# A change to a kernel

A Trainium2 kernel in raw Bass. Each change is traced through the code before it is run; then its result is given, and at the end why.

## The kernel

This version passes the check below. Parts that the changes do not touch are left out, as marked.

~~~python
import concourse.bass as bass
from concourse import mybir
F32 = mybir.dt.float32
F32R = mybir.dt.float32r
U8 = mybir.dt.uint8
ALU = mybir.AluOpType
ACT = mybir.ActivationFunctionType
AX = mybir.AxisListType
P = 128
EPS = 1e-5
FLT_MAX = 3.4028234663852886e38
HI, LO = 0, 1
PRODUCTS = ((HI, HI), (LO, HI), (HI, LO))
class Unit:
    def __init__(self, q, u):
        self.q, self.u = q, u
    def plus(self, d):
        return Unit(self.q + (self.u + d) // 2, (self.u + d) % 2)
    def slot(self):
        return (self.q % 2) * 2 + self.u
class Count:
    def __init__(self, nc, name, per, start=0):
        self.sem, self.per, self.start = nc.alloc_semaphore(name), per, start
    def after(self, unit, i):
        return unit.q * (2 * self.per) + (unit.u * self.per + self.start + i + 1)
    def wait(self, eng, unit, i):
        value = self.after(unit, i)
        if isinstance(value, int) and value <= self.start:
            return
        eng.wait_ge(self.sem, value)
class Tally:
    def __init__(self, nc, name, per):
        self.sem, self.per = nc.alloc_semaphore(name), per
    def wait(self, eng, block, i):
        value = block * self.per + (i + 1)
        if isinstance(value, int) and value <= 0:
            return
        eng.wait_ge(self.sem, value)
def build_block(nc, x, ctx, mask, qn_w, qn_b, cn_w, cn_b, n2_w, n2_b, q_w, kv_w, proj_w, proj_b,
                fc1_w, fc1_b, fc2_w, fc2_b, out):
    B, N, C = x.shape
    M = ctx.shape[1]
    HID = fc1_w.shape[1]
    H = 16
    D = C // H
    SCALE = D ** -0.5
    KT = C // P
    HG = P // D
    GM = HG * M
# ... lines 50 to 56 stand in the diff
    NB = B * N // TB
    JT = HID // P
    SETS = JT // 2
    assert B == 2 and N % UN == 0 and NU % 2 == 0 and NU >= 8 and NB >= 3 and SETS % 2 == 0 and NU == 16
    x_v = x.rearrange("b (n t p) c -> b p n t c", t=UT, p=P)
    mask_v = mask.rearrange("b (n t p) m -> b p n t m", t=UT, p=P)
    x2_dram = nc.dram_tensor("x2_scratch", [B * N, C], F32, kind="Internal").ap()
    x2_units = x2_dram.rearrange("(b n t p) c -> b p n t c", b=B, t=UT, p=P)
# ... lines 65 to 69 left out
    w2_scr = nc.dram_tensor("w2_scratch", [SETS, P, 4 * C], F32, kind="Internal").ap()
    base = 16512
    top = [base]
    def at(name, shape, dt, offset=None):
        size = 1 if dt is U8 else 4
        for s in shape[1:]:
            size *= s
        if offset is None:
            grain = 128 if size >= 1024 else 32
            offset = (top[0] + grain - 1) // grain * grain
            top[0] = offset + (size + 31) // 32 * 32
        return nc.alloc_sbuf_tensor_at(name, shape, dt, offset=offset)
    ident = at("ident", [P, P], F32)
# ... lines 83 to 86 left out
    region1 = top[0]
    wq = [at(f"wq{s}", [P, KT, C], F32R) for s in "hl"]
    xT = [at(f"xT{s}", [P, KT, UN], F32R) for s in "hl"]
    xhat = at("xhat", [P, UT, C], F32)
    kbd = [at(f"kbd{s}", [P, B, KT, GM], F32R) for s in "hl"]
    qT = [at(f"qT{s}", [P, KT, UN], F32R) for s in "hl"]
# ... lines 93 to 99 stand in the diff
    S1_at = top[0]
# ... lines 101 to 110 stand in the diff
    xr = at("xr", [P, 4, UT, C], F32)
    projb_at = top[0]
    projb = at("projb", [P, C], F32)
    S = [S0, S1]
# ... lines 115 to 118 left out
    assert xr_at % 128 == 0 and S0_at % 128 == 0 and PT_at % 128 == 0
    acc = [at(f"acc{t}", [P, C], F32) for t in range(BT - 3)]
    acc.append(at(f"acc{BT - 3}", [P, C], F32, offset=projb_at))
    acc += [at(f"acc{BT - 2 + i}", [P, C], F32, offset=xr_at + (2 * UT + i) * C * 4) for i in range(2)]
    fc2b = at("fc2b", [P, C], F32)
    region2 = top[0]
    kvw = at("kvw", [P, KT, 2 * C], F32)
    qraw = at("qraw", [P, KT, C], F32)
    praw = at("praw", [P, KT, C], F32)
    cx = at("cx", [P, B, C], F32)
    cxT = at("cxT", [P, KT, B, M], F32)
    rows = at("rows", [40, P], F32)
    cbn = at("cbn", [P, B, 6], F32)
    cmv = at("cmv", [P, B, 2], F32)
    cve = at("cve", [P, B], F32)
    crs = at("crs", [P, B], F32)
    end0 = top[0]
    top[0] = region2
    raw = at("raw", [P, KT, TB], F32)
    T1, T2, T4 = (at(f"T{i}", [P, 2, SB], F32) for i in (1, 2, 4))
    hring = [at(f"hring{i}", [P, C], F32) for i in range(2)]
    w1raw = at("w1raw", [P, 2, 2, 2 * P], F32)
    sums = at("sums", [P, 4, 2 * P], F32)
    ybuf_at = top[0]
# ... lines 143 to 147 left out
    end2 = top[0]
    assert end0 <= ybuf_at and end2 <= 229344, (end0, ybuf_at, end2)
    top[0] = ybuf_at
    nmax = at("nmax", [P, 2, UT, H], F32)
    esum = at("esum", [P, 2, UT, H], F32)
    rsum = at("rsum", [P, 2, UT, H], F32)
    top[0] = region1
    hop = [at(f"hop{i}", [P, 2, 2, SB], F32R) for i in range(7)]
    w2r = at("w2r", [P, 2, 2, 2, C], F32R)
    gT1_at = top[0]
    gT = [at("gT0", [P, 2, 2, TB], F32R, offset=PT_at), at("gT1", [P, 2, 2, TB], F32R)]
    assert top[0] >= S1_at
    w2raw = at("w2raw", [P, 2, C], F32)
    ybuf.append(at("ybuf3", [P, SB], F32))
    assert top[0] <= PT_at
    w1r = at("w1r", [P, 2, 7, 2, 2 * P], F32R, offset=S0_at)
    QNW, QNB, CNW, CNB, N2W, N2B, F1B = (4 * i for i in range(7))
    bank = [nc.alloc_psum_tensor(f"bank{i}", [P, 512], F32) for i in range(8)]
    bA, bS, bT, bV = bank[0:2], bank[2:4], bank[4:6], bank[6:8]
    bY, bX = bank[6:8], bank[4]
# ... lines 168 to 177 stand in the diff
    t_qbias, v_qbias, v_wscale, a_wq, v_wq, a_wp, v_wp = (sem(n) for n in ("t_qbias", "v_qbias", "v_wscale", "a_wq",
                                                                           "v_wq", "a_wp", "v_wp"))
    a_ctxT = sem("a_ctxT")
    d_qk = [sem(f"d_qw{k}") for k in range(KT)]
# ... lines 182 to 184 left out
    def count(name, per, start=0):
        return Count(nc, name, per, start)
    t_scores = count("t_scores", UT * KT)
    v_scores = count("v_scores", UT * KT, 2)
    v_max = count("v_max", UT)
    p_less = count("p_less", UT)
    a_exp = count("a_exp", UT)
# ... lines 192 to 202 stand in the diff
    a_xT = count("a_xT", UT)
    v_xT = count("v_xT", UT)
    t_q = count("t_q", UT, 1)
    a_q = count("a_q", UT)
    v_q = count("v_q", UT, 2)
    v_bn, v_mv, v_veps = count("v_bn", UT), count("v_mv", UT), count("v_veps", 1)
    p_rstd = count("p_rstd", 1)
    v_xhat = count("v_xhat", UT)
    p_projb = count("p_projb", UT)
    p_neg = count("p_neg", 1)
    counts1 = [v_scores, t_probT, a_probT, t_av, t_proj, v_res, t_q, v_q]
# ... lines 214 to 233 left out
    def f32(ap):
        return ap.bitcast(F32)
# ... lines 236 to 244 left out
    def pipeline(eng, step):
# ... lines 246 to 248 left out
        units(*LOOP, eng, lambda k: step(k, back=True, scores=True, front=True, norm=True))
        for n in range(LOOP[1], NU):
            step(static(n), back=True, scores=n + 1 < NU, front=n + 2 < NU, norm=n + 3 < NU,
                 norm2=NORM2.get(n), held=NORM2.get(n - 1), tail=n - (NU - 3) if n >= NU - 5 else None,
# ... lines 253 to 258 left out
    TILES = {1: (0, 1), 2: (2,), 3: (3, 4), 4: (5,), 5: (6, 7)}
    C_S4, C_S3, C_S2, C_S1, C_A11, C_A12, C_A22 = range(7)
    GROUPS = ((slice(C_A11, C_A22), w1raw[:, 0, :, :]), (slice(C_A22, 7), w1raw[:, 1, 1:2, :]),
              (slice(C_S1, C_A11), sums[:, C_S1:C_A11, :]), (slice(0, C_S1), sums[:, 0:C_S1, :]))
    FIRST, SECOND = slice(0, SB), slice(SB, TB)
# ... lines 264 to 267 left out
    M1, M2, M5, M6, M7, M3, M4 = range(7)
    MULS = ((C_A11, bank[0]), (C_A12, bank[1]), (C_S1, bank[2]), (C_S2, bank[3]), (C_S3, bank[5]), (C_S4, bank[0]),
            (C_A22, bank[1]))
    C11, U2, U3, U4, C12, C22, C21 = range(7)
    ADDS = ((0, M2, 1), (1, M6, 1), (2, M7, 1), (1, M5, 1), (1, M3, 1), (3, M5, 2), (2, M4, 2))
    GS = ((0, C11, 0, FIRST), (1, C12, 0, SECOND), (3, C22, 1, SECOND), (2, C21, 1, FIRST))
    def w2_in(s):
        return T1 if s == 0 else w2raw
    def w1_slot(s):
# ... lines 277 to 286 stand in the diff
        v = kbd[part][h * D:(h + 1) * D, :, 2 * h2:2 * h2 + 2, h * M:(h + 1) * M]
        return v.rearrange("p b g m -> p g b m")
    def key_psum(h2, h):
        return bank[4 + h2][h * D:(h + 1) * D, 0:2 * B * M].rearrange("p (g b m) -> p g b m", g=2, b=B)
# ... lines 291 to 293 left out
    def sync_program(sp):
# ... lines 295 to 300 left out
        sp.dma_start(cx[0:M, :, :], ctx.rearrange("b m c -> m b c")).then_inc(d_ctx, 16)
# ... lines 302 to 309 left out
        sp.dma_start(kvw[:, :, C:2 * C], kv_w[:, C:2 * C].rearrange("(k p) n -> p k n", p=P)).then_inc(d_vw, 16)
        sp.wait_ge(d_x[0], 16)
        load_x(static(2))
        sp.dma_start(praw[:, :, :], proj_w.rearrange("(k p) n -> p k n", p=P)).then_inc(d_pw, 16)
        sp.dma_start(projb[:, :], proj_b.rearrange("(a c) -> a c", a=1).to_broadcast([P, C])).then_inc(d_projb, 16)
        sp.wait_ge(d_x[1], 16)
        load_x(static(3))
# ... lines 317 to 322 stand in the diff
                         xr[:, bass.ds(k.slot(), 1), :, :]).then_inc(d_x2st, 16)
            if more:
                sp.wait_ge(d_x2st, k.q * 32 + (k.u * 16 + 16))
                load_x(k.plus(4))
                load_mask(k.plus(4))
# ... lines 328 to 331 left out
        def load_w1raw(s):
# ... lines 333 to 335 left out
            for half in range(2):
                sp.dma_start(w1raw[:, half, :, :].rearrange("p a (k n) -> p (a k) n", n=P),
                             fc1_v[s + half * SETS]).then_inc(d_w1raw, 16)
        def load_w2raw(s):
            if s == 0:
# ... lines 341 to 347 stand in the diff
                sp.dma_start(w2_in(s)[:, half, :], fc2_v[s + half * SETS]).then_inc(d_w2raw[s % 2], 16)
        def store_w1(s):
            v_w1.wait(sp, 0, 4 * s + 3)
            sp.dma_start(w1_scr[s], f32(w1r[:, w1_slot(s), :, :, :]).rearrange("p c d n -> p (c d n)")).then_inc(
# ... lines 352 to 367 left out
        def load_fc2b():
            sp.dma_start(fc2b[:, :], fc2_b.rearrange("(a c) -> a c", a=1).to_broadcast([P, C])).then_inc(d_fc2b, 16)
# ... lines 370 to 381 left out
        p_projb.wait(sp, last_unit, UT - 1)
# ... lines 383 to 390 left out
        step(last_unit, more=False)
        def block(b, before, first=False, last=False):
# ... lines 393 to 443 left out
    def gpsimd_program(pool):
        pool.memset(mhalf[:, :], -0.5).then_inc(p_half, 1)
        pool.memset(ident[:, :], 0.0).then_inc(p_ident, 1)
        pool.wait_ge(p_ident, 1)
        pool.affine_select(out=ident[:, :], in_=ident[:, :], compare_op=ALU.not_equal, fill=1.0, base=0,
                           pattern=[[-1, P]], channel_multiplier=1).then_inc(p_ident, 1)
        pool.memset(f32(kbd[LO][:, :, :, :]).rearrange("p a b c -> p (a b c)"), 0.0).then_inc(p_zkey, 1)
        pool.wait_ge(p_half, 1)
        def power(dst, src, n):
            return pool.tensor_tensor(dst, src, mhalf[0:n, 0:src.shape[1]], ALU.pow)
        def may_negate(n):
            pool.wait_ge(d_mask[n.u], n.q * 16 + 16)
            v_scores.wait(pool, n.plus(-2), UT * KT - 1)
# ... lines 457 to 459 left out
        def step(k, back=False, scores=False, front=False, norm=False, prep=None,
                 norm2=None, held=None, tail=None, bias=None):
# ... lines 462 to 464 left out
            def x_rstd():
                n = k.plus(3)
                v_veps.wait(pool, n, 0)
                v_xhat.wait(pool, n.plus(-1), UT - 1)
                power(rstd[:, :], veps[:, :], P).then_inc(p_rstd.sem, 1)
            def less_max(t):
                n = k.plus(1)
                v_max.wait(pool, n, t)
                v = S[n.u][:, t, :].rearrange("p (h m) -> p h m", h=H)
                pool.tensor_tensor(v, v, nmax[:, n.u, t, :].unsqueeze(2).to_broadcast([P, H, M]),
                                   ALU.add).then_inc(p_less.sem, 1)
            def probs(t):
                n = k.plus(1)
                v_rsum.wait(pool, n, t)
# ... lines 479 to 484 stand in the diff
                x_rstd()
# ... lines 486 to 491 stand in the diff
                return
            if prep == "scores":
                may_negate(k.plus(2))
                negative(k.plus(2))
# ... lines 496 to 502 left out
            if tail == -2:
                w1_sums(0)
            if tail == -1:
                hop_T(0, (0, 1))
            if tail == 0:
                hop_T(0, (2, 3))
            late = tail in (-2, -1, 0)
            if front:
                may_negate(k.plus(2))
            if back and not late and tail != 2:
                add_projb(k, 0)
            if front:
                negative(k.plus(2))
            if back and not late and tail != 2:
                add_projb(k, 1)
            if scores:
# ... lines 519 to 540 left out
        def w1_sums(s):
# ... lines 542 to 545 left out
            pool.tensor_tensor(sums[:, C_S3:C_S3 + 1, :], a11, a21, ALU.subtract).then_inc(p_sum.sem, 1)
            p_sum.wait(pool, 0, 4 * s)
            pool.tensor_tensor(sums[:, C_S2:C_S2 + 1, :], sums[:, C_S1:C_S1 + 1, :], a11,
                               ALU.subtract).then_inc(p_sum.sem, 1)
            p_sum.wait(pool, 0, 4 * s + 2)
            pool.tensor_tensor(sums[:, C_S4:C_S4 + 1, :], a12, sums[:, C_S2:C_S2 + 1, :],
                               ALU.subtract).then_inc(p_sum.sem, 1)
        def hop_T(b, which):
            if 0 in which:
# ... lines 555 to 557 left out
                pool.tensor_tensor(T1[:, :, :], B12, B11, ALU.subtract).then_inc(p_T.sem, 1)
            if 1 in which:
                pool.tensor_tensor(T3, B22, B12, ALU.subtract).then_inc(p_T.sem, 1)
            if 2 in which:
                p_T.wait(pool, b, 0)
                pool.tensor_tensor(T2[:, :, :], B22, T1[:, :, :], ALU.subtract).then_inc(p_T.sem, 1)
            if 3 in which:
                p_T.wait(pool, b, 2)
                pool.tensor_tensor(T4[:, :, :], B21, T2[:, :, :], ALU.subtract).then_inc(p_T.sem, 1)
        def w2_lo(s):
            a_w2.wait(pool, 0, s)
            pool.tensor_tensor(w2r[:, s % 2, :, LO, :], w2_in(s)[:, :, :], f32(w2r[:, s % 2, :, HI, :]),
                               ALU.subtract).then_inc(p_w2.sem, 1)
# ... lines 571 to 576 left out
        def block(b, before, first=False, last=False):
# ... lines 578 to 596 left out
    def scalar_program(act):
        for i in range(3, 7):
            load_row(act, i)
        act.dma_start(kvw[:, :, 0:C], kv_w[:, 0:C].rearrange("(k p) n -> p k n", p=P)).then_inc(d_kw, 16)
# ... lines 601 to 607 left out
        def q_row():
            act.wait_ge(t_qbias, 1)
            act.activation(qrow[0:1, :], bank[7][0:1, :], ACT.Copy, scale=SCALE).then_inc(a_qrow, 1)
        def wp_hi(k):
            if k == 0:
                act.wait_ge(d_pw, 16)
            act.activation(wp[HI][:, k, :], praw[:, k, :], ACT.Copy).then_inc(a_wp, 1)
        def values_out(b):
            act.wait_ge(t_vals, b + 1)
            act.activation(vtok[0:M, b, :], bank[6 + b][0:M, :], ACT.Copy).then_inc(a_vals, 1)
        act.wait_ge(p_half, 1)
        act.activation(qbias[:, :], mhalf[:, :], ACT.Copy)
        def ctxT_half():
            act.wait_ge(v_cols, 1)
            act.wait_ge(t_ctxT, 1)
            for k in range(KT):
                i = act.activation(cxT[:, k, 1, :], bank[3][:, k * M:(k + 1) * M], ACT.Identity,
                                   bias=cols[:, CNB + k:CNB + k + 1], scale=cols[:, CNW + k:CNW + k + 1])
            i.then_inc(a_ctxT, 1)
        def wq_hi(k):
            act.wait_ge(d_qk[k], 16)
            act.activation(wq[HI][:, k, :], qraw[:, k, :], ACT.Copy, scale=wscale[:, k:k + 1]).then_inc(a_wq, 1)
        def step(k, back=False, scores=False, front=False, norm=False, prep=None,
                 norm2=None, held=None, tail=None, bias=None):
            b, s, f = k, k.plus(1), k.plus(2)
            def x_hi(t):
                t_xT.wait(act, f, t)
                t_q.wait(act, f.plus(-1), UT - 1)
                act.activation(xT[HI][:, :, t * P:(t + 1) * P], bA[t][:, :].rearrange("p (k n) -> p k n", k=KT),
                               ACT.Copy).then_inc(a_xT.sem, 1)
            def q_hi(h):
                t_q.wait(act, f, h)
                for m in (2 * h, 2 * h + 1):
# ... lines 641 to 658 stand in the diff
                act.activation(v, v, ACT.Exp).then_inc(a_exp.sem, 1)
            if prep == "rows":
                return
            if prep == "q":
# ... lines 663 to 676 left out
                q_hi(0)
                q_hi(1)
                return
            if prep == "scores":
# ... lines 681 to 684 left out
                q_hi(0)
                exp_all(1)
                q_hi(1)
                values_out(1)
                return
            if front:
                x_hi(0)
                x_hi(1)
            if tail == 1:
                hop_hi(0, 0)
                hop_hi(0, 1)
# ... lines 696 to 732 stand in the diff
                w1_hi(0, 2)
                hop_hi(0, 3)
                w1_hi(0, 3)
            if tail == 2:
                hop_hi(0, 6)
# ... lines 738 to 740 left out
        def w1_hi(s, i):
            place, v = GROUPS[i]
            if i == 0:
                act.wait_ge(d_w1raw, 32 * (s + 1))
# ... lines 745 to 751 stand in the diff
            if i == 2:
                p_sum.wait(act, 0, 4 * s)
            if i == 3:
                p_sum.wait(act, 0, 4 * s + 3)
            act.activation(w1r[:, w1_slot(s), place, HI, :], v, ACT.Copy).then_inc(a_w1.sem, 1)
        def w2_hi(s):
# ... lines 758 to 761 left out
            act.activation(w2r[:, s % 2, :, HI, :], w2_in(s)[:, :, :], ACT.Copy).then_inc(a_w2.sem, 1)
        def h_raw(b, t):
# ... lines 764 to 766 left out
            bank_ = bA[0] if isinstance(b, int) and b == 0 else bX
            for k in range(KT):
                i = act.activation(raw[:, k, t * P:(t + 1) * P], bank_[:, k * P:(k + 1) * P], ACT.Identity,
                                   bias=cols[:, N2B + k:N2B + k + 1], scale=cols[:, N2W + k:N2W + k + 1])
            i.then_inc(a_raw.sem, 1)
        def hop_hi(b, i):
            if i == 0:
                a_raw.wait(act, b, BT - 1)
            if HOP_T[i] is not None:
                p_T.wait(act, b, HOP_T[i])
            if isinstance(b, int) and b == 0:
                if i == 0:
                    t_q.wait(act, last_unit, UT - 1)
                if i == 3:
                    t_scores.wait(act, last_unit, UT * KT - 1)
                if i == 6:
                    v_scores.wait(act, last_unit, UT * KT - 1)
            else:
                t_M.wait(act, b, i - 7)
            act.activation(hop[i][:, HI, :, :], HOPS[i], ACT.Copy).then_inc(a_hop.sem, 1)
        def m1_copy(b, s):
            t_M.wait(act, b, 7 * s + M1)
            v_glo.wait(act, b, 4 * (s - 1) + 1)
            act.activation(ybuf[1][:, :], bank[0][:, :], ACT.Copy).then_inc(a_cp.sem, 1)
        def gelu(b, s, i):
            n, add, half, v = GS[i]
# ... lines 793 to 799 left out
            act.activation(gT[s % 2][:, half, HI, v], y, ACT.Copy).then_inc(a_ghi.sem, 1)
        pipeline(act, step)
        def block(b, before, first=False, last=False):
            for s in range(SETS):
# ... lines 804 to 808 left out
                if first and s == 0:
                    t_proj.wait(act, last_unit, UT - 1)
# ... lines 811 to 836 left out
    def vector_program(dve):
        for c in counts1:
            dve.sem_inc(c.sem, c.start)
        dve.memset(f32(kbd[HI][:, :, :, :]).rearrange("p a b c -> p (a b c)"), 0.0).then_inc(v_zero, 1)
# ... lines 841 to 845 left out
        def ctx_variance():
# ... lines 847 to 851 left out
            dve.tensor_scalar(cve[0:M, :], cmv[0:M, :, 1], EPS, None, ALU.add).then_inc(v_cve, 1)
        def ctx_normed():
            dve.wait_ge(p_crs, 1)
# ... lines 855 to 863 left out
        def ctxT_half():
            dve.wait_ge(t_ctxT, 1)
            for k in range(KT):
                i = dve.tensor_scalar(cxT[:, k, 0, :], bank[2][:, k * M:(k + 1) * M],
                                      cols[:, CNW + k:CNW + k + 1], cols[:, CNB + k:CNB + k + 1], ALU.mult, ALU.add)
            i.then_inc(v_ctxT, 1)
        def wq_lo(k):
            dve.wait_ge(a_wq, k + 1)
            dve.scalar_tensor_tensor(out=wq[LO][:, k, :], in0=qraw[:, k, :], scalar=wscale[:, k:k + 1],
                                     in1=f32(wq[HI][:, k, :]), op0=ALU.mult, op1=ALU.subtract).then_inc(v_wq, 1)
# ... lines 874 to 876 left out
        def keys_lo(h2):
# ... lines 878 to 880 left out
            for h in range(HG):
                i = dve.tensor_tensor(key_block(LO, h2, h), key_psum(h2, h), f32(key_block(HI, h2, h)), ALU.subtract)
            i.then_inc(v_keys, 1)
        def proj_weights(tiles):
            for k in tiles:
                dve.wait_ge(a_wp, k + 1)
                dve.tensor_tensor(wp[LO][:, k, :], praw[:, k, :], f32(wp[HI][:, k, :]), ALU.subtract).then_inc(v_wp, 1)
        def step(k, back=False, scores=False, front=False, norm=False, prep=None,
                 norm2=None, held=None, tail=None, bias=None):
            b, s, f, n = k, k.plus(1), k.plus(2), k.plus(3)
            def masked(t, g_):
# ... lines 892 to 898 stand in the diff
                                  negm[:, s.u, t, :].unsqueeze(1).to_broadcast([P, HG, M]),
                                  ALU.add).then_inc(v_scores.sem, 1)
            def maximum(t):
                v_scores.wait(dve, s, (t + 1) * KT - 1)
                dve.tensor_reduce(nmax[:, s.u, t, :], S[s.u][:, t, :].rearrange("p (h m) -> p h m", h=H), AX.X,
                                  ALU.max, negate=True).then_inc(v_max.sem, 1)
            def x_lo(t):
                a_xT.wait(dve, f, t)
                v = slice(t * P, (t + 1) * P)
                dve.tensor_tensor(xT[LO][:, :, v], bA[t][:, :].rearrange("p (k n) -> p k n", k=KT),
                                  f32(xT[HI][:, :, v]), ALU.subtract).then_inc(v_xT.sem, 1)
            def q_lo(h):
                a_q.wait(dve, f, h)
                for m in (2 * h, 2 * h + 1):
                    i = dve.scalar_tensor_tensor(out=qT[LO][:, m, :], in0=bA[h][:, (m % 2) * UN:(m % 2 + 1) * UN],
# ... lines 914 to 923 stand in the diff
                                  ALU.add).then_inc(v_esum.sem, 1)
            def recip(t):
                v_esum.wait(dve, s, t)
                dve.reciprocal(rsum[:, s.u, t, :], esum[:, s.u, t, :]).then_inc(v_rsum.sem, 1)
            def stats(tiles=range(UT)):
                if tiles[0] == 0:
                    dve.wait_ge(d_x[n.u], n.q * 16 + 16)
                for t in tiles:
                    dve.bn_stats(bnst[:, t, :], xr[:, bass.ds(n.slot(), 1), t, :]).then_inc(v_bn.sem, 1)
            def variance():
                for t in range(UT):
# ... lines 935 to 943 stand in the diff
            def residual(t):
                t_proj.wait(dve, b, t)
                p_projb.wait(dve, b, t)
                v = xr[:, bass.ds(b.slot(), 1), t, :]
                dve.tensor_tensor(v, proj_bank(t, scores)[:, :].unsqueeze(1), v, ALU.add).then_inc(v_res.sem, 1)
# ... lines 949 to 958 left out
            if prep == "q":
                ctxT_half()
                n = f
                normed()
                n = k.plus(3)
# ... lines 964 to 984 left out
            if prep == "scores":
# ... lines 986 to 991 left out
                for g_ in range(KT):
                    masked(1, g_)
# ... lines 994 to 996 left out
                q_lo(0)
                exp_sum(1)
                recip(1)
                q_lo(1)
                return
            if scores:
                masked(0, 0)
                masked(0, 1)
            if front:
                x_lo(0)
                x_lo(1)
            if tail == 1:
                hop_lo(0, 0)
            if scores:
# ... lines 1011 to 1017 left out
            if scores:
                masked(1, 0)
                masked(1, 1)
# ... lines 1021 to 1026 stand in the diff
                variance()
# ... lines 1028 to 1061 stand in the diff
                y_add(0, 0, U2)
                hop_lo(0, 5)
            if scores:
                exp_sum(1)
                recip(1)
            if tail == 1:
                w1_lo(0, 0)
            if tail == 2:
                w1_lo(1, 0)
                w1_lo(1, 1)
            if back:
                residual(0)
            if tail == 1:
                hop_lo(0, 1)
            if tail == 2:
                hop_lo(0, 6)
            if back:
                residual(1)
            if tail == 1:
                w1_lo(0, 1)
                w1_lo(0, 2)
                hop_lo(0, 2)
        def w1_lo(s, i):
            place, v = GROUPS[i]
            a_w1.wait(dve, 0, 4 * s + i)
            dve.tensor_tensor(w1r[:, w1_slot(s), place, LO, :], v, f32(w1r[:, w1_slot(s), place, HI, :]),
                              ALU.subtract).then_inc(v_w1.sem, 1)
        def hop_lo(b, i):
            a_hop.wait(dve, b, i)
            dve.tensor_tensor(hop[i][:, LO, :, :], HOPS[i], f32(hop[i][:, HI, :, :]), ALU.subtract).then_inc(v_hop.sem, 1)
# ... lines 1092 to 1110 left out
        def g_lo(b, s, i):
            n, _, half, v = GS[i]
            a_ghi.wait(dve, b, 4 * s + i)
            dve.tensor_tensor(gT[s % 2][:, half, LO, v], ybuf[n][:, :], f32(gT[s % 2][:, half, HI, v]),
                              ALU.subtract).then_inc(v_glo.sem, 1)
# ... lines 1116 to 1121 left out
        def block(b, before, first=False, last=False):
# ... lines 1123 to 1127 left out
            for s in range(SETS):
                tiles = () if last else TILES.get(s, ())
# ... lines 1130 to 1163 left out
                if len(tiles) > 0:
                    h_stats(b + 1, tiles[0])
                    v_hbn.wait(dve, b + 1, tiles[0])
# ... lines 1167 to 1189 left out
                if len(tiles) > 1:
                    h_stats(b + 1, tiles[1])
                    v_hbn.wait(dve, b + 1, tiles[1])
# ... lines 1193 to 1215 left out
    def tensor_program(pe):
        pe.wait_ge(p_ident, 2)
# ... lines 1218 to 1222 left out
        pe.transpose(bank[7][:, 0:40], rows[:, :], ident[0:40, 0:40]).then_inc(t_cols, 1)
# ... lines 1224 to 1261 left out
        def step(k, back=False, scores=False, front=False, norm=False, prep=None,
                 norm2=None, held=None, tail=None, bias=None):
            b, s, f = k, k.plus(1), k.plus(2)
            def score(t, g_):
                i = t * KT + g_
# ... lines 1267 to 1271 left out
                if prep is None and i == 1:
                    v_res.wait(pe, k.plus(-1), 0)
                for n, (w, d) in enumerate(PRODUCTS):
                    mm = pe.matmul(s_bank(i, prep)[:, 0:GM], qT[d][:, g_, t * P:(t + 1) * P], kbd[w][:, s.u, g_, :],
                                   start=(n == 0), stop=(n == 2))
                mm.then_inc(t_scores.sem, 1)
            def x_T(t):
                v_xhat.wait(pe, f, t)
                v_q.wait(pe, f.plus(-1), t)
                if t == 0 and held is not None:
                    a_raw.wait(pe, 0, held)
                for c in range(KT):
                    mm = pe.transpose(bA[t][:, c * P:(c + 1) * P], xhat[:, t, c * P:(c + 1) * P], ident[:, :])
                mm.then_inc(t_xT.sem, 1)
            def q(m):
                if m == 0:
                    v_xT.wait(pe, f, UT - 1)
                n = 0
                for c in range(KT):
                    for w, d in PRODUCTS:
                        mm = pe.matmul(bA[m // 2][:, (m % 2) * UN:(m % 2 + 1) * UN], wq[w][:, c, m * P:(m + 1) * P],
                                       xT[d][:, c, :], start=(n == 0), stop=(n == 3 * KT - 1))
# ... lines 1294 to 1336 stand in the diff
            if prep == "q":
                ctx_T()
                q_bias(0)
                keys(0)
# ... lines 1341 to 1352 left out
            if prep == "scores":
# ... lines 1354 to 1361 left out
                for g_ in range(KT):
                    score(1, g_)
# ... lines 1364 to 1368 left out
            if scores and prep is None:
                score(0, 0)
                score(0, 1)
            if front and prep is None:
                x_T(0)
                x_T(1)
            if back:
# ... lines 1376 to 1381 stand in the diff
            if front:
                q(0)
            if scores and prep is None:
                score(1, 0)
# ... lines 1386 to 1415 stand in the diff
            if back:
                proj(0)
                proj(1)
        def mul(b, s, i, first=False):
            if s == 0:
                v_hop.wait(pe, b, i)
            if first:
                v_w1.wait(pe, 0, 4 * s + (0, 0, 2, 3, 3, 3, 3)[i])
            elif i == M1:
                pe.wait_ge(d_w1[w1_slot(s)], load_count(b, s))
            if first and s == 0:
                if i == M1:
                    v_q.wait(pe, last_unit, 0)
                elif i == M2:
                    v_q.wait(pe, last_unit, 1)
                elif i == M5:
                    v_scores.wait(pe, last_unit, UT * KT - 1)
# ... lines 1433 to 1439 stand in the diff
                v_c.wait(pe, b, 7 * (s - 1) + C21)
            elif i == M5:
                v_c.wait(pe, b, 7 * (s - 1) + C22)
            elif i == M6:
                v_c.wait(pe, b, 7 * (s - 1) + U2)
            elif i == M7:
                v_c.wait(pe, b, 7 * (s - 1) + U3)
            elif i == M3:
                a_cp.wait(pe, b, s)
            else:
                v_c.wait(pe, b, 7 * s + C11)
            c, bank_ = MULS[i]
            for kk in range(2):
                for n, (w, d) in enumerate(PRODUCTS):
                    mm = pe.matmul(bank_[:, :], w1r[:, w1_slot(s), c, w, kk * P:(kk + 1) * P], hop[i][:, d, kk, :],
                                   start=(kk == 0 and n == 0), stop=(kk == 1 and n == 2))
            mm.then_inc(t_M.sem, 1)
        def h_T(b, t):
            v_hhat.wait(pe, b, t)
            a_raw.wait(pe, b, t - 1)
            bank_ = bA[0] if isinstance(b, int) and b == 0 else bX
            for c in range(KT):
                mm = pe.transpose(bank_[:, c * P:(c + 1) * P], hring[t % 2][:, c * P:(c + 1) * P], ident[:, :])
            mm.then_inc(t_hT.sem, 1)
# ... lines 1464 to 1468 left out
        def fc2(b, s, t, first=False):
# ... lines 1470 to 1473 left out
            if first and s == 0 and t == 0:
                v_res.wait(pe, last_unit, UT - 1)
            v_acc.wait(pe, b, BT * s + t - 2)
            n = 0
            for j in range(2):
                for w, d in PRODUCTS:
                    mm = pe.matmul(bY[t % 2][:, :], gT[s % 2][:, j, d, t * P:(t + 1) * P], w2r[:, s % 2, j, w, :],
                                   start=(n == 0), stop=(n == 5))
                    n += 1
            mm.then_inc(t_fc2.sem, 1)
        pipeline(pe, step)
        def block(b, before, first=False, last=False):
# ... lines 1486 to 1490 left out
            for s in range(SETS):
                tiles = () if last else TILES.get(s, ())
# ... lines 1493 to 1517 left out
def kernel(**inputs):
# ... lines 1519 to 1523 left out
    for name in INPUTS:
        a = np.ascontiguousarray(inputs[name])
        arrays[f"in_{name}"] = a
        args.append(nc.dram_tensor(f"in_{name}", a.shape, mybir.dt.from_np(a.dtype), kind="ExternalInput").ap())
    args.append(nc.dram_tensor("out_0", inputs["x"].shape, F32, kind="ExternalOutput").ap())
    build_block(nc, *args)
    return run_bass_kernel_spmd(nc, [arrays], core_ids=[0]).results[0]["out_0"]
~~~

## The check

Each version is built for the chip and then run in the instruction-level simulator with its race detector on. The run must end, and the outputs must be finite and agree with the reference within bounds. A version can fail by a data race, a semaphore race, a deadlock, NaN or inf, wrong values, a read of memory that it has not written, or a refusal by the build. The simulator fills memory that was never written with NaN and refuses most reads of bytes that still belong to an earlier tile. The race detector takes semaphore waits and drains, with what follows from them, as order. Queue order serves between TensorE's matmuls and transposes, except in the row-tile case below; on another engine it does not order a compute instruction's write after an earlier compute instruction's read, whatever the distance. It also counts as data races, when nothing orders them, two engines on one PSUM bank and 32-partition quadrant, reads included; two matmuls from different row tiles of one tiling mode into one bank and quadrant; and two Pool instructions in which different Q7 cores both read or both write the same 16 partitions, the cores being counted from each operand's start partition. A wait on an engine's compute instruction covers its earlier compute instructions. Most reads of SBUF or PSUM bytes last written under another tensor's name are refused, padding included.

## Change 1, to the kernel above

~~~diff
--- before.py
+++ after.py
@@ -50,7 +50,11 @@
     UT = 2
     UN = UT * P
     NU = B * N // UN
-    assert KT == 4 and HG * P == 512
+    PR = 2
+    START = [min(i * P, 2 * GM - P) for i in range(-(-2 * GM // P))]
+    CH = len(START)
+    TR = 3
+    assert KT == 4 and H == PR * 2 * HG and CH == 5
     SB = 512
     TB = 2 * SB
     BT = TB // P
@@ -93,7 +97,8 @@
     mask_in = at("mask_in", [P, 2, UT, M], U8)
     negm = at("negm", [P, 2, UT, M], F32)
     wp = [at(f"wp{s}", [P, KT, C], F32R) for s in "hl"]
-    vtok = at("vtok", [P, B, C], F32)
+    vbd1 = at("vbd1", [P, PR, 3 * HG, D], F32)
+    top[0] += B * C * 4 - PR * 3 * HG * D * 4
     qrow = at("qrow", [1, C], F32, offset=top[0])
     aT = [at(f"aT{s}", [P, KT, UN], F32R) for s in "hl"]
     top[0] = (top[0] + 127) // 128 * 128
@@ -101,10 +106,15 @@
     S1 = at("S1", [P, UT, H * M], F32)
     top[0] = (top[0] + 127) // 128 * 128
     PT_at = top[0]
-    PT = at("PT", [P, H, UN], F32)
+    PT = at("PT", [P, PR, CH, UN], F32)
+    top[0] += H * UN * 4 - PR * CH * UN * 4
     top[0] = (top[0] + 127) // 128 * 128
     S0_at = top[0]
     S0 = at("S0", [P, UT, H * M], F32)
+    vbd0 = at("vbd0", [P, PR, 3 * HG, D], F32)
+    assert top[0] <= S0_at + 7 * 4 * P * 4
+    vtok = at("vtok", [P, B, C], F32)
+    vbd = [vbd0, vbd1]
     xr_at = S0_at + 2 * 7 * 4 * P * 4 - 2 * UT * C * 4
     assert top[0] <= xr_at
     top[0] = xr_at
@@ -168,10 +178,11 @@
     def sem(name):
         return nc.alloc_semaphore(name)
     d_rows, d_ctx, d_kw, d_vw, d_pw, d_projb = (sem(f"d_{n}") for n in ("rows", "ctx", "kw", "vw", "pw", "projb"))
+    d_vbd = [sem("d_vbd0"), sem("d_vbd1")]
     d_x = [sem("d_x0"), sem("d_x1")]
     d_mask = [sem("d_mask0"), sem("d_mask1")]
     d_x2st = sem("d_x2st")
-    p_ident, p_half, p_crs = (sem(f"p_{n}") for n in ("ident", "half", "crs"))
+    p_ident, p_half, p_zero, p_crs = (sem(f"p_{n}") for n in ("ident", "half", "zero", "crs"))
     t_cols, v_cols, v_cve, v_ctx, t_ctxT, v_ctxT = (sem(n) for n in
                                                     ("t_cols", "v_cols", "v_cve", "v_ctx", "t_ctxT", "v_ctxT"))
     t_keys, a_keys, v_keys, t_vals, a_vals = (sem(n) for n in ("t_keys", "a_keys", "v_keys", "t_vals", "a_vals"))
@@ -192,11 +203,11 @@
     v_esum = count("v_esum", UT)
     v_rsum = count("v_rsum", UT)
     p_prob = count("p_prob", UT)
-    t_probT = count("t_probT", KT * UT, 1)
-    a_probT = count("a_probT", KT * UT, 2)
-    t_av = count("t_av", KT, 1)
-    a_av = count("a_av", KT)
-    v_av = count("v_av", KT)
+    t_probT = count("t_probT", PR * TR, 1)
+    a_probT = count("a_probT", PR * TR, 3)
+    t_av = count("t_av", PR, 1)
+    a_av = count("a_av", PR)
+    v_av = count("v_av", PR)
     t_proj = count("t_proj", UT, 1)
     v_res = count("v_res", UT, 2)
     t_xT = count("t_xT", UT)
@@ -277,10 +288,23 @@
         return (s + 1) % 2
     def load_count(block, s):
         return (block - 1) * (16 * SETS // 2) + 16 * (s // 2 + 1)
+    PIECES = []
+    for odd in range(2):
+        for h in range(HG):
+            head0 = odd * GM + h * M
+            for i in range(CH):
+                own0 = START[i - 1] + P if i else 0
+                r0, r1 = max(head0, own0), min(head0 + M, START[i] + P)
+                if r0 < r1:
+                    PIECES.append((odd, h, i, r0, r1, head0 >= own0))
+    FIRSTS = [x for x in PIECES if x[5]]
+    SECONDS = [x for x in PIECES if not x[5]]
+    PIECES = FIRSTS + SECONDS
+    assert len(FIRSTS) == 2 * HG and sorted(x[1] for x in SECONDS) == list(range(HG))
     def s_bank(i, prep):
         return bS[i % 2] if prep is None else (bS + bT)[i % 4]
     def proj_bank(t, scores):
-        return bS[1] if t == 0 and scores else bV[t]
+        return bV[1] if t == 1 else bS[1] if scores else bT[0]
     last_unit = static(NU - 1)
     last_even = static(NU - 2)
     def key_block(part, h2, h):
@@ -317,6 +341,15 @@
         for n in (2, 3):
             p_neg.wait(sp, static(n - 2), 0)
             load_mask(static(n))
+        sp.wait_ge(p_zero, 2)
+        for b in range(B):
+            sp.wait_ge(a_vals, b + 1)
+            for n, (odd, h, i, r0, r1, _) in enumerate(PIECES):
+                head0 = odd * GM + h * M
+                sp.dma_start(
+                    vbd[b][r0 - START[i]:r1 - START[i], :, n, :],
+                    vtok[r0 - head0:r1 - head0, b, :].rearrange(
+                        "p (a o n) -> p a o n", a=PR, n=P)[:, :, odd, h * D:(h + 1) * D]).then_inc(d_vbd[b], 16)
         def step(k, more=True):
             v_res.wait(sp, k, UT - 1)
             sp.dma_start(x2_units[k.u][:, bass.ds(k.q, 1), :, :],
@@ -341,7 +374,7 @@
                 v_hop.wait(sp, 0, 2)
                 p_T.wait(sp, 0, 2)
             elif s == 1:
-                t_probT.wait(sp, last_unit, KT * UT - 1)
+                t_probT.wait(sp, last_unit, PR * TR - 1)
             else:
                 p_w2.wait(sp, 0, s - 1)
             for half in range(2):
@@ -479,6 +512,8 @@
                 v = S[n.u][:, t, :].rearrange("p (h m) -> p h m", h=H)
                 pool.tensor_tensor(v, v, rsum[:, n.u, t, :].unsqueeze(2).to_broadcast([P, H, M]),
                                    ALU.mult).then_inc(p_prob.sem, 1)
+            def zero_values(b):
+                pool.memset(vbd[b][:, :, :, :].rearrange("p a b c -> p (a b c)"), 0.0).then_inc(p_zero, 1)
             if prep == "rows":
                 pool.wait_ge(v_cve, 1)
                 power(crs[0:M, :], cve[0:M, :], M).then_inc(p_crs, 1)
@@ -486,6 +521,8 @@
                 return
             if prep == "q":
                 v_xhat.wait(pool, k.plus(2), UT - 1)
+                zero_values(0)
+                zero_values(1)
                 may_negate(k.plus(2))
                 negative(k.plus(2))
                 x_rstd()
@@ -641,18 +678,21 @@
                     i = act.activation(qT[HI][:, m, :], bA[h][:, (m % 2) * UN:(m % 2 + 1) * UN], ACT.Identity,
                                        bias=qbias[:, m:m + 1])
                 i.then_inc(a_q.sem, 1)
-            def prob_out(g_):
-                if g_ == 0:
-                    t_av.wait(act, b.plus(-1), KT - 1)
+            def prob_out(pair):
+                if pair == 0:
+                    t_av.wait(act, b.plus(-1), PR - 1)
                 for t in range(UT):
-                    t_probT.wait(act, b, g_ * UT + t)
-                    act.activation(PT[0:M, g_ * HG:(g_ + 1) * HG, t * P:(t + 1) * P],
-                                   bT[t][0:M, :].rearrange("p (h n) -> p h n", h=HG), ACT.Copy).then_inc(a_probT.sem, 1)
-            def av_hi(g_):
-                if g_ == 0:
+                    t_probT.wait(act, b, pair * TR + t)
+                    act.activation(PT[:, pair, 0:4, t * P:(t + 1) * P], bT[t][:, :].rearrange("p (c n) -> p c n", c=4),
+                                   ACT.Copy).then_inc(a_probT.sem, 1)
+                t_probT.wait(act, b, pair * TR + 2)
+                act.activation(PT[:, pair, 4, :], bV[1][:, 0:UN], ACT.Copy).then_inc(a_probT.sem, 1)
+            def av_hi(pair):
+                if pair == 0:
                     t_proj.wait(act, b.plus(-1), UT - 1)
-                t_av.wait(act, b, g_)
-                act.activation(aT[HI][:, g_, :], bV[g_ % 2][:, 0:UN], ACT.Copy).then_inc(a_av.sem, 1)
+                t_av.wait(act, b, pair)
+                act.activation(aT[HI][:, 2 * pair:2 * pair + 2, :], bV[0][:, :].rearrange("p (g n) -> p g n", g=2),
+                               ACT.Copy).then_inc(a_av.sem, 1)
             def exp_all(t):
                 p_less.wait(act, s, t)
                 v = S[s.u][:, t, :]
@@ -696,37 +736,35 @@
                 hop_hi(0, 2)
             if back:
                 prob_out(0)
-                prob_out(1)
             if front:
                 q_hi(0)
+            if tail == 2:
+                m1_copy(0, 0)
             if tail == 1:
                 w1_hi(0, 0)
                 w1_hi(0, 1)
-            if tail == 2:
-                m1_copy(0, 0)
-            if back:
+            if back and (tail == 1 or tail == 2):
                 av_hi(0)
-                prob_out(2)
             if scores:
                 exp_all(0)
+            if back and not (tail == 1 or tail == 2):
+                av_hi(0)
+            if back:
+                prob_out(1)
             if tail == 2:
                 hop_hi(0, 4)
-            if back:
+                hop_hi(0, 5)
+            if tail == 1:
                 av_hi(1)
-                prob_out(3)
-            if tail == 2:
-                hop_hi(0, 5)
-            if back:
-                av_hi(2)
             if scores:
                 exp_all(1)
+            if front:
+                q_hi(1)
+            if back and tail != 1:
+                av_hi(1)
             if tail == 2:
                 w1_hi(1, 0)
                 w1_hi(1, 1)
-            if back:
-                av_hi(3)
-            if front:
-                q_hi(1)
             if norm2 is not None:
                 h_raw(0, norm2)
             if tail == 1:
@@ -745,7 +783,7 @@
                 if s == 0:
                     act.wait_ge(d_x2st, 16 * (NU - 2))
                 elif s == 1:
-                    t_probT.wait(act, last_even, KT * UT - 1)
+                    t_probT.wait(act, last_even, PR * TR - 1)
                 else:
                     t_M.wait(act, 0, 7 * (s - 2) + 6)
                     act.wait_ge(d_w1st[w1_slot(s)], 16 * (s // 2))
@@ -892,7 +930,7 @@
                 i = t * KT + g_
                 if i == 0:
                     p_neg.wait(dve, s, 0)
-                    t_probT.wait(dve, s.plus(-2), KT * UT - 1)
+                    t_probT.wait(dve, s.plus(-2), PR * TR - 1)
                 t_scores.wait(dve, s, i)
                 dve.tensor_tensor(S[s.u][:, t, g_ * GM:(g_ + 1) * GM].rearrange("p (h m) -> p h m", h=HG),
                                   s_bank(i, prep)[:, 0:GM].rearrange("p (h m) -> p h m", h=HG),
@@ -914,10 +952,11 @@
                                                  scalar=qbias[:, m:m + 1], in1=f32(qT[HI][:, m, :]),
                                                  op0=ALU.add, op1=ALU.subtract)
                 i.then_inc(v_q.sem, 1)
-            def av_lo(g_):
-                a_av.wait(dve, b, g_)
-                dve.tensor_tensor(aT[LO][:, g_, :], bV[g_ % 2][:, 0:UN], f32(aT[HI][:, g_, :]),
-                                  ALU.subtract).then_inc(v_av.sem, 1)
+            def av_lo(pair):
+                a_av.wait(dve, b, pair)
+                v = slice(2 * pair, 2 * pair + 2)
+                dve.tensor_tensor(aT[LO][:, v, :], bV[0][:, :].rearrange("p (g n) -> p g n", g=2),
+                                  f32(aT[HI][:, v, :]), ALU.subtract).then_inc(v_av.sem, 1)
             def exp_sum(t):
                 a_exp.wait(dve, s, t)
                 dve.tensor_reduce(esum[:, s.u, t, :], S[s.u][:, t, :].rearrange("p (h m) -> p h m", h=H), AX.X,
@@ -935,9 +974,9 @@
                     dve.bn_aggr(mv[:, t, :], bnst[:, t, :]).then_inc(v_mv.sem, 1)
                 v_mv.wait(dve, n, UT - 1)
                 dve.tensor_scalar(veps[:, :], mv[:, :, 1], EPS, None, ALU.add).then_inc(v_veps.sem, 1)
-            def normed(tiles=range(UT)):
+            def normed():
                 p_rstd.wait(dve, n, 0)
-                for t in tiles:
+                for t in range(UT):
                     t_xT.wait(dve, n.plus(-1), t)
                     dve.tensor_scalar(xhat[:, t:t + 1, :], xr[:, bass.ds(n.slot(), 1), t, :], mv[:, t, 0:1],
                                       rstd[:, t:t + 1], ALU.subtract, ALU.mult).then_inc(v_xhat.sem, 1)
@@ -1021,6 +1060,8 @@
             if norm:
                 stats()
                 v_bn.wait(dve, n, UT - 1)
+            if tail == 1:
+                av_lo(0)
             if scores:
                 masked(1, 2)
             if norm:
@@ -1028,34 +1069,28 @@
             if scores:
                 masked(1, 3)
                 maximum(1)
+            if tail == 1:
+                av_lo(1)
             if tail == 2:
                 w1_lo(0, 3)
                 hop_lo(0, 3)
-            if back:
+            if front:
+                q_lo(0)
+            if back and tail != 1:
                 av_lo(0)
             if tail == 2:
                 y_add(0, 0, C11)
-            if front:
-                q_lo(0)
-            if tail == 1:
-                av_lo(1)
             if scores:
                 exp_sum(0)
                 recip(0)
             if norm2 is not None:
                 h_normed(0, norm2)
+            if tail == 2:
+                hop_lo(0, 4)
+            if norm:
+                normed()
             if back and tail != 1:
                 av_lo(1)
-            if tail == 2:
-                hop_lo(0, 4)
-            if back:
-                av_lo(2)
-            if norm:
-                normed((0,))
-            if back:
-                av_lo(3)
-            if norm:
-                normed((1,))
             if front:
                 q_lo(1)
             if tail == 2:
@@ -1294,43 +1329,45 @@
                         n += 1
                 if m % 2:
                     mm.then_inc(t_q.sem, 1)
-            def prob_T1(g_, t):
-                if g_ == 0:
-                    p_prob.wait(pe, b, t)
-                a_probT.wait(pe, b, g_ * UT + t - 2)
-                for h in range(HG):
-                    r = (g_ * HG + h) * M
-                    mm = pe.transpose(bT[t][0:M, h * P:(h + 1) * P], S[b.u][:, t, r:r + M], ident[:, :])
+            def prob_T(pair):
+                for t in range(UT):
+                    if pair == 0:
+                        p_prob.wait(pe, b, t)
+                    a_probT.wait(pe, b, (pair - 1) * TR + t)
+                    for i in range(4):
+                        r = pair * 2 * GM + START[i]
+                        mm = pe.transpose(bT[t][:, i * P:(i + 1) * P], S[b.u][:, t, r:r + P], ident[:, :])
+                    mm.then_inc(t_probT.sem, 1)
+                a_probT.wait(pe, b, (pair - 1) * TR + 2)
+                if pair == 0:
+                    v_res.wait(pe, b.plus(-1), 1)
+                for t in range(UT):
+                    r = pair * 2 * GM + START[4]
+                    mm = pe.transpose(bV[1][:, t * P:(t + 1) * P], S[b.u][:, t, r:r + P], ident[:, :])
                 mm.then_inc(t_probT.sem, 1)
-            def prob_T(g_):
-                for t in range(UT):
-                    prob_T1(g_, t)
-            def av(g_):
-                if g_ == 0:
-                    pe.wait_ge(a_vals, b.u + 1)
-                a_probT.wait(pe, b, g_ * UT + UT - 1)
-                if g_ == 1:
-                    v_res.wait(pe, b.plus(-1), 1)
-                elif g_ > 1:
-                    v_av.wait(pe, b, g_ - 2)
-                for h in range(HG):
+            def av(pair):
+                if pair == 0:
+                    pe.wait_ge(d_vbd[b.u], 16 * len(PIECES))
+                else:
+                    v_av.wait(pe, b, 0)
+                a_probT.wait(pe, b, pair * TR + TR - 1)
+                split = [x[:2] for x in SECONDS]
+                for n, (odd, h, i, r0, r1, first) in enumerate(PIECES):
                     r = slice(h * D, (h + 1) * D)
-                    mm = pe.matmul(bV[g_ % 2][r, 0:UN], vtok[0:M, b.u, g_ * P + h * D:g_ * P + (h + 1) * D],
-                                   PT[0:M, g_ * HG + h, :], start=True, stop=True, tile_position=(0, h * D))
+                    mm = pe.matmul(bV[0][r, odd * UN:(odd + 1) * UN], vbd[b.u][:, pair, n, :], PT[:, pair, i, :],
+                                   start=first, stop=(not first or (odd, h) not in split), tile_position=(0, h * D))
                 mm.then_inc(t_av.sem, 1)
             def proj(t):
-                n = 0
+                bank_ = proj_bank(t, scores)
                 if t == 0 and scores:
                     v_scores.wait(pe, s, UT * KT - 1)
-                elif t == 0:
-                    v_av.wait(pe, b, KT - 2)
-                for c in range(KT):
-                    if t == 0:
-                        v_av.wait(pe, b, c)
-                    for w, d in PRODUCTS:
-                        mm = pe.matmul(proj_bank(t, scores)[:, :], aT[d][:, c, t * P:(t + 1) * P], wp[w][:, c, :],
-                                       start=(n == 0), stop=(n == 3 * KT - 1))
-                        n += 1
+                terms = [(c, w, d) for pair in range(PR) for lo in (HI, LO) for c in (2 * pair, 2 * pair + 1)
+                         for w, d in PRODUCTS if d == lo]
+                for n, (c, w, d) in enumerate(terms):
+                    if t == 0 and c % 2 == 0 and w == HI:
+                        (a_av, v_av)[d].wait(pe, b, c // 2)
+                    mm = pe.matmul(bank_[:, :], aT[d][:, c, t * P:(t + 1) * P], wp[w][:, c, :],
+                                   start=(n == 0), stop=(n == len(terms) - 1))
                 mm.then_inc(t_proj.sem, 1)
             if prep == "rows":
                 return
@@ -1376,6 +1413,7 @@
                 prob_T(0)
             if tail == 2:
                 mul(0, 0, M1, first=True)
+                mul(0, 0, M2, first=True)
             if scores and prep is None:
                 score(0, 2)
                 score(0, 3)
@@ -1386,30 +1424,24 @@
                 score(1, 1)
             if front:
                 q(1)
-            if back:
+            if tail == 1:
+                av(0)
                 prob_T(1)
             if scores and prep is None:
                 score(1, 2)
                 score(1, 3)
-            if tail == 2:
-                mul(0, 0, M2, first=True)
-            if back:
+            if back and tail != 1:
                 av(0)
-                prob_T(2)
+                prob_T(1)
             if front:
                 q(2)
+                q(3)
             if tail == 2:
                 mul(0, 0, M5, first=True)
             if back:
                 av(1)
-                prob_T(3)
-                av(2)
-            if front:
-                q(3)
             if tail == 2:
                 mul(0, 0, M6, first=True)
-            if back:
-                av(3)
             if norm2 is not None:
                 v_q.wait(pe, f, 0)
                 h_T(0, norm2)
@@ -1433,7 +1465,7 @@
                 elif i == M6:
                     v_res.wait(pe, last_even, 0)
                 elif i == M7:
-                    a_probT.wait(pe, last_unit, KT * UT - 1)
+                    a_probT.wait(pe, last_unit, PR * TR - 1)
             if i == M1:
                 v_c.wait(pe, b, 7 * (s - 1) + C12)
             elif i == M2:
~~~

### Trace

1. The diff, in order.
 - Constants PR=2, START, CH=5, TR=3.
 - `vtok` moves behind S0; `vbd1` takes its old place, `vbd0` sits behind S0, and PT becomes [P,2,5,256].
 - Semaphores `d_vbd` and `p_zero` are added. Counts t_probT/a_probT have 6 per unit (starts 1 and 3); t_av/a_av/v_av have 2 per unit.
 - PIECES is added. `proj_bank` becomes bV[1], bS[1] or bT[0].
 - SP issues the value DMAs, and Pool issues two memsets.
 - ScalarE `prob_out`/`av_hi`, VectorE `av_lo`/`normed`, and PE `prob_T`/`av`/`proj` are rewritten and reordered. M2 moves earlier.

2. Shapes. KT=4 gives C=512, D=32, HG=4. CH=5 needs 64 < M <= 80. M is not printed; M=77 serves as the sample, so GM=308 and START=[0,128,256,384,488].
 - PT takes 10240 B of the reserved 16384.
 - After S0 (9856 B), vbd0 ends at 12928, under the asserted 14336. vtok ends at 17024, under xr_at at 20480.
 - vbd1 takes 3072 of 4096 B. The layout asserts hold.

3. PIECES by hand, as (odd, h, i).
 - Firsts: (0,0,0), (0,1,0), (0,2,1), (0,3,1), (1,0,2), (1,1,3), (1,2,3), (1,3,4).
 - Seconds: (0,1,1), (0,3,2), (1,0,3), (1,2,4).
 - That is 12 = 3*HG slots, and the assert on SECONDS holds.
 - Tile 4 starts at row 488. Piece (1,2,4) owns rows 512..539, so partitions 24..51, and the overlap stays zero in vbd.

4. Are vbd and PT written before `av` reads them? Both memsets signal `p_zero`, and SP waits for 2. SP then waits for `a_vals`, and PE waits for `d_vbd[b.u]` at 16*12=192, the full total. PT chunks 0..3 come from bT and chunk 4 from bV[1], all 128 partitions. `a_probT.wait(pe, b, pair*TR+2)` covers the three copies. Closed.

5. Aliases in the tail. `w1r` slot 0 overlaps vbd0. ScalarE writes it in `w1_hi(1,0)` at tail 2, after its own wait on `t_av` of unit 14, the last reader of vbd0. Slot 1 overlaps part of vtok, whose DMA reads precede `d_vbd`, then `av`, then `t_av`. gT1 overlaps vbd1, and the block waits for `t_proj` of the last unit. All close.

6. Is bT[0], the last unit's new `proj(0)` bank, free? `av(1)` has waited for all of unit 15's probability copies. A later `h_T(1,0)` writes bank 4 and waits `v_hhat(1,0)`, a VectorE instruction issued after `residual(0)`; that wait covers the read. bS[1] with scores is guarded by `v_scores` before and by `v_res.wait(pe, k.plus(-1), 0)` in the next score. M2 writes bank 1 behind `v_q(last_unit,1)`, and both its v_hop and v_w1 come from tail 1. No fault here.

7. bV[1] is bank 7, and `prob_T(0)` now transposes into it. In steady state the previous `residual(1)` is waited for by `v_res.wait(pe, b.plus(-1), 1)`. What protects the first use, unit 0?
 - The preparation ends on ScalarE with `q_hi(0)`, `exp_all(1)`, `q_hi(1)`, `values_out(1)`. The last reads `bank[6 + b][0:M, :]` with b=1: bank 7, columns 0..511.
 - PE in step 0 runs score(0,0), score(0,1), x_T(0), x_T(1), then prob_T(0).

8. The waits before those bank 7 transposes, in numbers.
 - `a_probT.wait(pe, b, (pair-1)*TR + 2)`: 0+3-1+1=3, met by the start value 3.
 - `v_res` of unit -1, index 1: -4+2+2+1+1=2, met by the start value 2.
 - `p_prob(0,1)` comes from rsum, esum and `a_exp(0,1)`, which is `exp_all(1)`, issued before `values_out(1)`.
 - x_T(1) waits v_q(1,1)=6, the `q_lo(1)` after `q_hi(1)`, which also precedes `values_out(1)`.
 - `v_xhat(2,·)` comes from VectorE, which is not shown waiting for a later ScalarE instruction.
 - `x_hi` of step 0 follows `values_out(1)` on ScalarE, but PE meets it only in `q(0)`, after `prob_T(0)`.

9. The old code first wrote bank 7 in `av(1)`, behind `a_probT` of unit 0, a ScalarE increment after `values_out(1)`. The new wait reaching `a_vals` runs through SP and `d_vbd` in `av(0)`, also after `prob_T(0)`. Thus nothing printed orders the ScalarE read of bank 7, quadrants 0..2, against the PE write. The Trainium skill's PSUM page says engines touching one bank and quadrant at once collide, and asks for a semaphore guard per bank and quadrant. The middle of `score` and parts of the preparation are left out; no printed line points to an `a_vals` wait there.

10. Accumulation in `av`. All first pieces use `start=True`, into bV[0], quadrant h, columns odd*256. In quadrant 1, (0,1) starts, then (1,1) starts, then second (0,1) runs with start=False. The PSUM page says a first matmul clears the bits over the whole bank in its quadrants. So (1,1) clears the bits of columns 0..255, and the second part overwrites rows 77..127 of head 1 instead of adding. Quadrant 3 loses the same way. Quadrants 0 and 2 have the split on odd=1, started last, and are right. On a chip this gives finite wrong values on every schedule.

11. `proj`: pair 0 waits a_av(0) for the HI terms and v_av(0) for LO, then pair 1 likewise; 12 terms per bank. `av(1)` waits `v_av(0)` before rewriting bV[0]. `av_hi(1)` on ScalarE waits for t_av index 1. In tail 1, PE's `av(0)` needs only `prob_out(0)` and precedes `prob_T(1)`; ScalarE runs `av_hi(0)` before `prob_out(1)`. No cycle appears.

12. Two faults stand. On a chip the lost partial sums would show only when outputs are compared. The unordered bank 7 pair arises at unit 0, in the first real step, and the detector needs only missing order, not overlap in time. The forecast is a data race between `values_out(1)` and the first transposes into bV[1]; should an unseen wait order them, the second fault remains.

Verdict before the run: it fails with a data race (chance of passing: 4 in 100).

### Result

The version failed with a data race.

~~~text
PsumBankConflict: PSUM bank conflict (core 0): PE WRITE(bank7) and the earlier Activation READ(bank7) both use PSUM bank 7, partitions 0-31, and nothing orders them: the earlier instruction is Activation instruction #43 and engine PE is only synchronized with Activation instructions through #42.
Prior Instruction I-1362 : ACT Activation wait:S[t_vals]>=2 out=[dt.float32@vtok_75_set+512:[[1024, 77], [1, 512]]] in=[dt.float32@bank7_set:[[512, 77], [1, 512]], 0, 1, 0] func=ActivationFunctionType.Copy  update:S[a_vals]++1
Current Instruction I-5943 :  PE Matmult wait:S[v_res]>=R[PE_tmp_5940] out=[dt.float32@bank7_set:[[512, 128], [1, 128]]] in=[dt.float32@ident_49_set:[[128, 128], [1, 128]], dt.float32@S0_73_set+488:[[2464, 128], [1, 128]]] start_tensor_calc=True stop_tensor_calc=True is_transpose=True tile_size=(128, 128) tile_position=(0, 0) 
~~~

## Trying a fix

Steps 7 to 9 name it: Activation #43 is `values_out(1)` reading bank 7, and the PE write is `prob_T(0)`'s tile 4, with PE ordered only through #42. `a_vals` must reach `B` first. Step 10's lost sums are also mended: each second piece must directly follow its first.

~~~diff
--- before.py
+++ after.py
@@ -300,5 +300,4 @@
     FIRSTS = [x for x in PIECES if x[5]]
     SECONDS = [x for x in PIECES if not x[5]]
-    PIECES = FIRSTS + SECONDS
     assert len(FIRSTS) == 2 * HG and sorted(x[1] for x in SECONDS) == list(range(HG))
     def s_bank(i, prep):
@@ -1341,4 +1340,5 @@
                 a_probT.wait(pe, b, (pair - 1) * TR + 2)
                 if pair == 0:
+                    pe.wait_ge(a_vals, B)
                     v_res.wait(pe, b.plus(-1), 1)
                 for t in range(UT):
~~~

`values_out(1)` raises `a_vals` to 2 in preparation, needing nothing from step 0, so the wait orders the bank 7 read without a cycle. Natural piece order finishes each split head before the next start in its quadrant; SP and PE share the numbering, so the 12 slots and 192 total stay. Bank 6 is already ordered through `d_vbd`. A fault in left-out lines, hidden by the early stop, is the main risk. Chance of passing: 81 in 100.

The patched version passed the check.

The run confirms that the bank 7 pair is now ordered and that outputs agree; the patched version was not run on a chip. The wait cures the race, giving up only the overlap with `values_out(1)` at unit 0. The piece-order hunk was not tested alone, so it is not proven necessary. "must directly follow its first" is too strong: a second piece need only precede the next `start=True` in its quadrant.

## Why change 1 failed

The deciding rule is the one in the Trainium skill's PSUM page: two engines on one bank and quadrant need an order, reads included. Before the change, `av(1)` made the first main-loop write of bank 7. It came behind `a_probT.wait(pe, b, g_ * UT + UT - 1)`, whose ScalarE increment follows the preparation read. A chip has the same hazard: a collision on overlap, or lost values if PE goes first.

The trace in hindsight. Steps 7 to 9 decided the cause. One detail is false: step 3 gives piece (1,2,4) rows 512..539 and partitions 24..51, but `r1` = 539 is an excluded end, so the piece owns rows 512..538, partitions 24..50. Nothing later in the trace rests on it. The message confirms the sample M = 77. It also settles the doubt in step 9 about left-out lines: no unseen wait ordered the pair.

Step 10's lost sums on a chip follow from the PSUM page's zero-region rule, but the failing run stopped before that fault could show, and no run had it alone. In the patched version (0,1) and (0,3) finish their second pieces before `start=True` of (1,1) and (1,3) in the same quadrants. Step 5's closure of gT1 leans partly on left-out block lines.

To carry over. When a change moves the first use of a PSUM bank earlier in an engine's program, evaluate every wait before it for the first unit, start values included, and check that, for each other engine that reads or writes that bank in the setup phase, some wait covers its last access there in each quadrant that the first use touches.
